# Edge-masked attention, normalization, relational mean aggregation and a gated normalized output

A Trainium2 kernel in raw Bass, and a series of changes to it. Each change is traced through the code, then its result is given.

The kernel streams 144 weight units through a ring of four slots in `raw`, `w_hi` and `w_lo`. The sync queue loads a unit, the Scalar engine writes its high part, and the Pool engine writes its low part, except unit 0, whose low part comes from the Vector engine. The Tensor engine forms each weight product from three matmuls on the high and low parts and accumulates in eight PSUM banks, which Scalar and Vector empty. Between the tiles the Vector engine builds one-hot columns of the edges, which the Tensor engine turns into masks and counts. Counted semaphores such as `lo_split`, `hi_split`, `unit_done`, `f_lo` and `oh_used` order the five queues, and several SBUF regions hold different tensors in turn.

## The inputs

The reference program's inputs, by name, type and shape:

~~~text
x: float32 [384, 1024]
src: int32 [6528]
dst: int32 [6528]
edge_type_5: int32 [6528]
edge_type_8: int32 [6528]
L0_gnn_edge_type_weights: float32 [4]
L0_gnn_wq: float32 [1024, 1024]
L0_gnn_bq: float32 [1024]
L0_gnn_wk: float32 [1024, 1024]
L0_gnn_bk: float32 [1024]
L0_gnn_wv: float32 [1024, 1024]
L0_gnn_bv: float32 [1024]
L0_gnn_wiq: float32 [1024, 1024]
L0_gnn_biq: float32 [1024]
L0_gnn_wik: float32 [1024, 1024]
L0_gnn_bik: float32 [1024]
L0_gnn_wiv: float32 [1024, 1024]
L0_gnn_biv: float32 [1024]
L0_gnn_wo: float32 [1024, 1024]
L0_gnn_bo: float32 [1024]
L1_gnn_weight: float32 [8, 1024, 1024]
L1_gnn_root: float32 [1024, 1024]
L1_gnn_bias: float32 [1024]
L1_gnn_w_gate: float32 [2048, 1024]
L1_gnn_b_gate: float32 [1024]
~~~

## The kernel

This version passes the check below. Parts that the changes do not touch are left out, as marked.

~~~python
import concourse.bass as bass
from concourse import mybir
from contextlib import ExitStack
F32 = mybir.dt.float32
F32R = mybir.dt.float32r
BF16 = mybir.dt.bfloat16
F16 = mybir.dt.float16
I32 = mybir.dt.int32
ALU = mybir.AluOpType
ACT = mybir.ActivationFunctionType
AX = mybir.AxisListType
P = 128
N = 384
NT = N // P
D = 1024
KT = D // P
H = 16
DH = D // H
E = 6528
EC = E // P
R = 8
EPS = 1e-5
HALF = 512
UNIT = KT * P
RING = 4
# ... lines 26 to 28 left out
U_WO = 6 * KT
U_ROOT = 7 * KT
U_REL = 8 * KT
U_GX = U_REL + R * KT
U_GU = U_GX + KT
UNITS = U_GU + KT
XC = 4
KEY_PIECES = KT - RING
OH = 3
DIGIT_BITS = 3
DIGIT_SLOTS = 4
DIGIT_LIMIT = float(2 ** (DIGIT_BITS * R))
HALVES = ((0, 27), (27, EC))
FIELD = 4096
FIELD_BITS = 12
ABSENT = -1e30
SCORE_SCALE = 1.0 / (DH ** 0.5)
def build(nc, x_nat, x_t, edges, keys_src, keys_dst, type_w, bias_f, bo, bias, b_gate, weights, out):
    ctx = ExitStack()
    with ctx:
# ... lines 49 to 51 left out
        def region(size):
            at = place[0]
            place[0] += (size + 31) // 32 * 32
            return at
        def sb(name, cols, dt, at=None, parts=P):
            size = cols * (2 if dt in (BF16, F16) else 4)
            if at is None:
                at = region(size)
            return nc.alloc_sbuf_tensor_at(name, [parts, cols], dt, offset=at)
# ... lines 61 to 63 left out
        ACTS = KT * N
# ... lines 65 to 90 left out
        digits = sb("digits", NT * N, I32, z1b + NT * N * 4)
        both_i = sb("both_i", 2 * N, I32, z1b)
        low_i = sb("low_i", N, I32, z1b + 2 * N * 4)
        high_i = sb("high_i", N, I32, z1b + 3 * N * 4)
        key_src = sb("key_src", E, I32, z2)
        key_row = sb("key_row", E, F32, z2)
        key_dst = sb("key_dst", E, I32, z2 + E * 4)
        t2_hi = sb("t2_hi", 2 * ACTS, F32R, z2)
        t2_lo = sb("t2_lo", 2 * ACTS, F32R, z2 + 2 * ACTS * 4)
        a_hi = sb("a_hi", R * NT * N, F32R, z2)
        ut_hi = sb("ut_hi", ACTS, F32R, z2)
        ut_lo = sb("ut_lo", ACTS, F32R, z2 + ACTS * 4)
        result = sb("result", ACTS, F32, z2 + 2 * ACTS * 4)
# ... lines 104 to 130 left out
        C_SRC, C_DST, C_CODE, C_REL = (i * EC for i in range(4))
# ... lines 132 to 151 left out
        bank = [ctx.enter_context(nc.psum_tensor(f"bank{i}", [P, HALF], F32)) for i in range(8)]
        def sem(name):
            return ctx.enter_context(nc.semaphore(name))
        raw_loaded = [sem(f"raw_loaded{j}") for j in range(RING)]
        hi_split = sem("hi_split")
        lo_split = sem("lo_split")
        unit_done = sem("unit_done")
        x_loaded = [sem(f"x_loaded{c}") for c in range(XC)]
        small_loaded = sem("small_loaded")
        keys_loaded = [sem(f"keys_loaded{c}") for c in range(KEY_PIECES)]
        const_made = sem("const_made")
        x_hi = sem("x_hi")
        x_ready = sem("x_ready")
        f_hi = sem("f_hi")
        f_lo = sem("f_lo")
        rows_cast = sem("rows_cast")
        cols_turned = sem("cols_turned")
        dve = sem("dve")
        oh_ready = sem("oh_ready")
        oh_used = sem("oh_used")
        digits_saved = sem("digits_saved")
        mask_read = sem("mask_read")
        digit_cut = sem("digit_cut")
        digit_taken = sem("digit_taken")
# ... lines 176 to 231 left out
        out_made = sem("out_made")
        stored = sem("stored")
        CODE0 = 4
        def used_after(n):
            half, p = divmod(n, 4)
            return 2 * EC + 4 * sum(b - a for a, b in HALVES[:half]) + (p + 1) * (HALVES[half][1] - HALVES[half][0])
        MASK_GROUPS = (0, 0, 0, 2, 2, 2, 2, 0)
        MASK_BEFORE_K2 = sum(MASK_GROUPS)
        assert (MASK_BEFORE_K2 + KT + 1) * OH == EC
        CNT_BANKS = 4
        def turned(t, half):
            return bank[(4 if t == 2 else 6) + half][:, :].rearrange("p (k n) -> p k n", k=KT // 2)
        def x1t_tile(x1t, t, half):
            return x1t[:, half * (ACTS // 2):(half + 1) * (ACTS // 2)]\
                .rearrange("p (k n) -> p k n", k=KT // 2)[:, :, t * P:(t + 1) * P]
        block = ctx.enter_context(nc.Block())
        @block.sync
        def _(sp):
            for c in range(XC):
                s = slice(c * ACTS // XC, (c + 1) * ACTS // XC)
                sp.dma_start(xt_raw[:, s], x_t[:, s]).then_inc(x_loaded[c], 16)
                if c == 0:
                    sp.dma_start(raw[:, 0:UNIT], weights[0]).then_inc(raw_loaded[0], 16)
            for j in range(1, RING):
                sp.dma_start(raw[:, j * UNIT:(j + 1) * UNIT], weights[j]).then_inc(raw_loaded[j], 16)
            sp.dma_start(bias_col[:, :], bias_f).then_inc(small_loaded, 16)
            sp.dma_start(erow_i[:, :], edges).then_inc(small_loaded, 16)
            sp.dma_start(tw[:, :], type_w.partition_broadcast(P)).then_inc(small_loaded, 16)
            def load(u, j):
                sp.wait_ge(lo_split, u - RING + 1)
                sp.dma_start(raw[:, j * UNIT:(j + 1) * UNIT],
                             weights[bass.ds(u, 1)].rearrange("a p n -> (a p) n")).then_inc(raw_loaded[j], 16)
            for u in range(RING, KT):
                load(u, u % RING)
                for dst, src in ((key_src, keys_src), (key_dst, keys_dst)):
                    piece = slice((u - RING) * E // KEY_PIECES, (u - RING + 1) * E // KEY_PIECES)
                    sp.dma_start(dst[:, piece], src[piece].partition_broadcast(P))\
                      .then_inc(keys_loaded[u - RING], 16)
            with sp.Fori(2, U_WO // RING + 1) as i:
                for j in range(RING):
                    load(i * RING + j, j)
            sp.wait_ge(score_done, H * NT)
            sp.dma_start(x1[:, :], x_nat).then_inc(xres_loaded, 16)
            sp.wait_ge(logit_made, H * NT)
            sp.dma_start(row_bias[:, :], bo.partition_broadcast(P)).then_inc(bo_loaded, 16)
            with sp.Fori(U_WO // RING + 1, U_REL // RING) as i:
                for j in range(RING):
                    load(i * RING + j, j)
            sp.wait_ge(xb_made, 1)
            sp.dma_start(row_bias[:, :], bias.partition_broadcast(P)).then_inc(rb_loaded, 16)
            with sp.Fori(U_REL // RING, UNITS // RING) as i:
                for j in range(RING):
                    load(i * RING + j, j)
            sp.wait_ge(u_made, 2 * NT)
            sp.dma_start(row_bias[:, :], b_gate.partition_broadcast(P)).then_inc(bg_loaded, 16)
            for t in range(NT):
                sp.wait_ge(out_made, t + 1)
                sp.dma_start(out[t], result[:, t * D:(t + 1) * D]).then_inc(stored, 16)
            sp.wait_ge(stored, 16 * NT)
        @block.gpsimd
        def _(pool):
            g = nc.gpsimd
            g.memset(ident[:, :], 0.0).then_inc(const_made, 1)
            g.memset(ones[:, :], 1.0).then_inc(const_made, 1)
            g.memset(nhalf[:, :], -0.5).then_inc(const_made, 1)
            g.iota(iota_i[:, :], pattern=[[1, N]], base=0, channel_multiplier=0).then_inc(const_made, 1)
            g.iota(erow_s[:, 0:P], pattern=[[0, P]], base=CODE0, channel_multiplier=4).then_inc(const_made, 1)
            pool.wait_ge(const_made, 5)
            g.affine_select(out=ident[:, :], in_=ident[:, :], compare_op=ALU.not_equal, fill=1.0, base=0,
                            pattern=[[-1, P]], channel_multiplier=1).then_inc(const_made, 1)
            g.affine_select(out=later[:, :], in_=ones[:, :], compare_op=ALU.is_gt, fill=0.0, base=0,
                            pattern=[[1, P]], channel_multiplier=-1).then_inc(const_made, 1)
            def split_lo(u, j):
                pool.wait_ge(hi_split, u + 1)
                s = slice(j * UNIT, (j + 1) * UNIT)
                g.tensor_tensor(w_lo[:, s], raw[:, s], w_hi[:, s], ALU.subtract).then_inc(lo_split, 1)
            pool.wait_ge(lo_split, 1)
            for j in range(1, RING):
                split_lo(j, j)
            with pool.Fori(1, U_WO // RING + 1) as i:
                for j in range(RING):
                    split_lo(i * RING + j, j)
            for h in range(H):
                b = h % 3
                pool.wait_ge(rsum, h + 1)
                for t in range(NT):
                    s = slice(t * N, (t + 1) * N)
                    r = sm[:, 12 * b + 9 + t:12 * b + 10 + t]
                    g.tensor_scalar(prob[b][:, s], prob[b][:, s], r, 1.0, ALU.mult, ALU.mult).then_inc(prob_ready, 1)
            with pool.Fori(U_WO // RING + 1, U_ROOT // RING) as i:
                for j in range(RING):
                    split_lo(i * RING + j, j)
            for j in range(RING // 2):
                split_lo(U_ROOT + j, j)
            def inv_std(n):
                pool.wait_ge(var_made, n + 1)
                t = n % NT
                g.tensor_tensor(rstd[:, t:t + 1], vare[:, t:t + 1], nhalf[:, t:t + 1],
                                ALU.pow).then_inc(rstd_made, 1)
            for t in range(NT):
                inv_std(t)
            for j in range(RING // 2, RING):
                split_lo(U_ROOT + j, j)
            with pool.Fori(U_ROOT // RING + 1, UNITS // RING) as i:
                for j in range(RING):
                    split_lo(i * RING + j, j)
            for t in range(NT):
                inv_std(NT + t)
        @block.scalar
        def _(act):
            a = nc.scalar
            def split_hi(u, j, i):
                act.wait_ge(raw_loaded[j], 16 * (i + 1))
                s = slice(j * UNIT, (j + 1) * UNIT)
                a.activation(w_hi[:, s], raw[:, s], ACT.Copy).then_inc(hi_split, 1)
            def split_unit(u):
                if u < UNITS:
                    if u >= RING:
                        act.wait_ge(unit_done, u - RING + 1)
                    split_hi(u, u % RING, u // RING)
            for c in range(XC):
# ... lines 353 to 363 left out
            def split_next(first_round, j, lead=0):
                act.wait_ge(raw_loaded[j % RING], (first_round + (j - lead) // RING + 2) * 16)
                s = slice(j % RING * UNIT, (j % RING + 1) * UNIT)
                a.activation(w_hi[:, s], raw[:, s], ACT.Copy).then_inc(hi_split, 1)
            with act.Fori(0, 3) as i:
                for j in range(KT):
                    u = i * KT + j
                    act.wait_ge(unit_done, u + 1)
                    a.activation(t1_hi[:, bass.ds(u * N, N)], bank[j % RING][:, 0:N], ACT.Identity,
                                 bias=bias_col[:, bass.ds(u, 1)]).then_inc(f_hi, 1)
                    split_next(i * 2, j)
            with act.Fori(0, 2) as i:
                for j in range(KT):
                    u = i * KT + j
                    act.wait_ge(unit_done, u + U_F2 + 1)
                    a.activation(t2_hi[:, bass.ds(u * N, N)], bank[j % RING][:, 0:N], ACT.Identity,
                                 bias=bias_col[:, bass.ds(u + U_F2, 1)]).then_inc(f_hi, 1)
# ... lines 381 to 383 left out
            for n in range(2 * NT):
                if n // 2 < NT - 1:
                    act.wait_ge(v_summed, n // 2 + 1)
                else:
                    act.wait_ge(unit_done, U_WO)
                a.activation(v2_hi[:, n * HALF:(n + 1) * HALF], bank[n][:, :], ACT.Copy).then_inc(v_hi, 1)
            for u in range(U_WO + RING - 2, U_WO + RING):
                split_unit(u)
            def softmax(h):
                b = h % 3
                act.wait_ge(negmax, h + 1)
                if h >= 3:
                    act.wait_ge(p_turned, NT * (h - 2))
                for t in range(NT):
                    s = slice((h % 2 * NT + t) * N, (h % 2 * NT + t + 1) * N)
                    a.activation(prob[b][:, t * N:(t + 1) * N], logit[:, s], ACT.Exp, scale=SCORE_SCALE,
                                 bias=sm[:, 12 * b + 3 + t:12 * b + 4 + t],
                                 accum_out=sm[:, 12 * b + 6 + t:12 * b + 7 + t]).then_inc(exp_done, 1)
            def take_pt(h):
                b = h % 2
                for m in range(NT):
                    act.wait_ge(p_turned, NT * h + m + 1)
                    if h >= 2 and m == 0:
                        act.wait_ge(pv_done, h - 1)
                    s = slice((b * NT + m) * N, (b * NT + m + 1) * N)
                    a.activation(pt_hi[:, s], bank[4 + m][:, 0:N], ACT.Copy).then_inc(pt_hi_made, 1)
            def take_o(h):
                act.wait_ge(pv_done, h + 1)
                q = slice(DH * (h % 2), DH * (h % 2) + DH)
                s = slice(h // 2 * N, (h // 2 + 1) * N)
                a.activation(o_hi[q, s], bank[7][q, 0:N], ACT.Identity,
                             bias=bias_col[q, 5 * KT + h // 2:5 * KT + h // 2 + 1]).then_inc(o_hi_made, 1)
# ... lines 416 to 433 left out
            def take_x1t(t):
                for half in range(2):
                    act.wait_ge(x1_turned, 2 * t + half + 1)
                    a.activation(x1t_tile(x1t_hi, t, half), turned(t, half), ACT.Copy).then_inc(x1t_hi_made, 1)
# ... lines 438 to 453 left out
                a.activation(rcount[:, r * N:(r + 1) * N], bank[2 + r % CNT_BANKS][:, 0:N],
                             ACT.Copy).then_inc(cnt_taken, 1)
            for t in range(1, NT):
                take_x1t(t)
            for u in range(U_ROOT + RING - 1, U_REL + RING - 1):
                split_unit(u)
                if u == U_ROOT + RING:
                    a.activation(x1h_hi[:, :], x1[:, :], ACT.Copy).then_inc(x1h_hi_made, 1)
            def take_mean(n, k):
                act.wait_ge(mean_scaled, n + 1)
                act.wait_ge(unit_done, n + (U_REL - 1))
                b = k % 2
                a.activation(mean_hi[:, b * N:(b + 1) * N], bank[6 + b][:, 0:N],
                             ACT.Copy).then_inc(mean_hi_made, 1)
            with act.Fori(0, R) as r:
                for k in range(KT):
                    n = r * KT + k
                    take_mean(n, k)
                    act.wait_ge(unit_done, n + U_REL)
                    split_next(r * 2 + U_REL // RING, k + RING - 1, RING)
            act.wait_ge(unit_done, U_GX)
            split_unit(U_GX + RING - 1)
            for k in range(KT):
# ... lines 477 to 488 left out
        def _(v):
            d = nc.vector
            chained = [0]
            def after(ins):
                chained[0] += 1
                ins.then_inc(dve, 1)
                v.wait_ge(dve, chained[0])
            d.memset(dup_junk[:, :], 0.0).then_inc(f_lo, RING)
            d.memset(sm[:, :], 0.0).then_inc(oh_used, OH)
            d.memset(rstd[:, :], 0.0).then_inc(mean_ready, 1)
            for c in range(XC):
                s = slice(c * ACTS // XC, (c + 1) * ACTS // XC)
                v.wait_ge(x_hi, c + 1)
                d.tensor_tensor(xt_lo[:, s], xt_raw[:, s], xt_hi[:, s], ALU.subtract).then_inc(x_ready, 1)
                if c == 0:
                    v.wait_ge(hi_split, 1)
                    d.tensor_tensor(w_lo[:, 0:UNIT], raw[:, 0:UNIT], w_hi[:, 0:UNIT],
                                    ALU.subtract).then_inc(lo_split, 1)
            v.wait_ge(small_loaded, 48)
            v.wait_ge(const_made, 5)
# ... lines 509 to 518 left out
            v.wait_ge(tw_act, 1)
            d.tensor_scalar(tw2[:, :], tw2[:, :], 1.0, None, ALU.add).then_inc(tw_dve, 1)
            v.wait_ge(tw_act, 2)
            v.wait_ge(tw_dve, 2)
# ... lines 523 to 531 left out
            power8 = w_digit[:, :].bitcast(F32)
            def take_tile(u, j):
                v.wait_ge(f_hi, u + 1)
                d.scalar_tensor_tensor(t1_lo[:, bass.ds(u * N, N)], bank[j % RING][:, 0:N],
                                       bias_col[:, bass.ds(u, 1)], t1_hi[:, bass.ds(u * N, N)],
                                       ALU.add, ALU.subtract).then_inc(f_lo, 1)
            for u in range(KT):
                take_tile(u, u)
                if u >= RING:
                    v.wait_ge(keys_loaded[u - RING], 2 * 16)
                    s = slice((u - RING) * E // KEY_PIECES, (u - RING + 1) * E // KEY_PIECES)
                    after(d.scalar_tensor_tensor(key_row[:, s], key_src[:, s], float(N), key_dst[:, s],
                                                 ALU.mult, ALU.add))
            def find_later(c):
                d.scalar_tensor_tensor(dup_junk[:, :], key_row[:, bass.ds(c * P, P)],
                                       key_col[:, bass.ds(c, 1)], later[:, :],
                                       ALU.is_equal, ALU.mult, accum_out=dup[:, bass.ds(c, 1)])\
                 .then_inc(dve, 1)
            def one_hots(c, n, slot, w, w_at):
                v.wait_ge(oh_used, n + 1)
                s = slice(slot * N, (slot + 1) * N)
                d.tensor_scalar(src_oh[:, s], iota16[:, :], cols[:, bass.ds(c + C_SRC, 1)], None,
                                ALU.is_equal).then_inc(oh_ready, 1)
                d.tensor_scalar(dst_oh[:, s], iota16[:, :], cols[:, bass.ds(c + C_DST, 1)],
                                w[:, bass.ds(c + w_at, 1)], ALU.is_equal, ALU.mult).then_inc(oh_ready, 1)
            chained0 = chained[0]
            with v.Fori(1, 3) as i:
                for j in range(KT):
                    c0 = i * (OH * KT) + (j - KT) * OH
                    for c in range(OH):
                        one_hots(c0 + c, c0 + c, c, power8, 0)
                    take_tile(i * KT + j, j)
                    for c in range(OH):
                        v.wait_ge(dve, c0 + (c + chained0))
                        find_later(c0 + c)
            chained[0] += 2 * OH * KT
            for c in range(2 * OH * KT, EC):
                one_hots(c, c, c % OH, power8, 0)
                v.wait_ge(dve, chained[0])
                find_later(c)
                chained[0] += 1
            v.wait_ge(dve, chained[0])
            after(d.scalar_tensor_tensor(w_code[:, :], dup[:, :], 0.0, cols[:, C_CODE:C_CODE + EC],
                                         ALU.is_equal, ALU.mult))
            def take_tile2(u, j):
                v.wait_ge(f_hi, u + (U_F2 + 1))
                d.scalar_tensor_tensor(t2_lo[:, bass.ds(u * N, N)], bank[j % RING][:, 0:N],
                                       bias_col[:, bass.ds(u + U_F2, 1)],
                                       t2_hi[:, bass.ds(u * N, N)],
                                       ALU.add, ALU.subtract).then_inc(f_lo, 1)
            for j in range(KT):
                if j == 2:
# ... lines 584 to 590 left out
            with v.Fori(0, KT // RING) as i:
                for j in range(RING):
                    for c in range(OH):
                        n = i * (RING * OH) + ((MASK_BEFORE_K2 + j) * OH + c)
                        one_hots(n, n + EC, c, w_code, 0)
                    take_tile2(i * RING + (KT + j), j)
            for n in range(EC - OH, EC):
                one_hots(n, EC + n, n % OH, w_code, 0)
            v.wait_ge(oh_used, OH + 2 * EC)
            for t in range(NT):
                s = slice(t * N, (t + 1) * N)
                d.tensor_scalar(m_code[:, s], bank[4 + t][:, 0:N].bitcast(I32), 23, None,
                                ALU.logical_shift_right).then_inc(mask_read, 1)
            v.wait_ge(mask_read, NT)
# ... lines 605 to 620 left out
            def take_v_lo(n):
                s = slice(n * HALF, (n + 1) * HALF)
                v.wait_ge(v_hi, n + 1)
                d.tensor_tensor(v2_lo[:, s], bank[n][:, :], v2_hi[:, s],
                                ALU.subtract).then_inc(v_ready, 1)
            def logits(h):
                b = h % 3
# ... lines 628 to 637 left out
                d.tensor_scalar(sm[:, 12 * b + 3:12 * b + 6], sm[:, 12 * b:12 * b + 3], -SCORE_SCALE, None,
                                ALU.mult).then_inc(negmax, 1)
            def sums(h):
                b = h % 3
                v.wait_ge(exp_done, NT * (h + 1))
                d.reciprocal(sm[:, 12 * b + 9:12 * b + 12], sm[:, 12 * b + 6:12 * b + 9]).then_inc(rsum, 1)
            def take_pt_lo(h):
                b = h % 2
                for m in range(NT):
                    v.wait_ge(pt_hi_made, NT * h + m + 1)
                    s = slice((b * NT + m) * N, (b * NT + m + 1) * N)
                    d.tensor_tensor(pt_lo[:, s], bank[4 + m][:, 0:N], pt_hi[:, s],
                                    ALU.subtract).then_inc(pt_ready, 1)
            def take_o_lo(h):
                v.wait_ge(o_hi_made, h + 1)
                q = slice(DH * (h % 2), DH * (h % 2) + DH)
                s = slice(h // 2 * N, (h // 2 + 1) * N)
                d.scalar_tensor_tensor(o_lo[q, s], bank[7][q, 0:N], bias_col[q, 5 * KT + h // 2:5 * KT + h // 2 + 1],
                                       o_hi[q, s], ALU.add, ALU.subtract).then_inc(o_ready, 1)
            for n in range(4):
                take_v_lo(n)
# ... lines 659 to 684 left out
            d.tensor_copy(dup_junk[:, 0:1], sm[:, 0:1]).then_inc(xb_made, 1)
            def row_stats(t, half, src):
                after(d.bn_stats(stats[:, 12 * t + 6 * half:12 * t + 6 * half + 6],
                                 src[:, t * D + half * HALF:t * D + (half + 1) * HALF]))
            def norm_stats(t):
                after(d.bn_aggr(mv[:, 2 * t:2 * t + 2], stats[:, 12 * t:12 * t + 12]))
                d.tensor_scalar(vare[:, t:t + 1], mv[:, 2 * t + 1:2 * t + 2], EPS, None,
                                ALU.add).then_inc(var_made, 1)
            def apply_norm(t):
                v.wait_ge(rstd_made, t + 1)
                s = slice(t * D, (t + 1) * D)
                d.tensor_scalar(x1[:, s], x1[:, s], mv[:, 2 * t:2 * t + 1], rstd[:, t:t + 1],
                                ALU.subtract, ALU.mult).then_inc(x1_made, 1)
            def take_x1t_lo(t):
                for half in range(2):
                    v.wait_ge(x1t_hi_made, 2 * t + half + 1)
                    d.tensor_tensor(x1t_tile(x1t_lo, t, half), turned(t, half), x1t_tile(x1t_hi, t, half),
                                    ALU.subtract).then_inc(x1t_ready, 1)
            for t in range(NT):
                if t < NT - 1:
                    v.wait_ge(wo_summed, t + 1)
                else:
                    v.wait_ge(unit_done, U_ROOT)
                for half in range(2):
                    s = slice(t * D + half * HALF, t * D + (half + 1) * HALF)
                    d.tensor_tensor(x1[:, s], bank[2 * t + half][:, :], x1[:, s], ALU.add).then_inc(res_made, 1)
                v.wait_ge(res_made, 2 * (t + 1))
                for half in range(2):
# ... lines 713 to 723 left out
            def general_counts():
                waited = [0]
                def then(ins):
                    waited[0] += 1
                    ins.then_inc(general, 1)
                    v.wait_ge(general, waited[0])
                for p in range(R // 2):
                    weight = w_rel[:, p * EC:(p + 1) * EC]
                    rel = cols[:, C_REL:C_REL + EC]
                    then(d.tensor_scalar(weight, rel, float(2 * p + 1), float(FIELD), ALU.is_equal, ALU.mult))
                    then(d.scalar_tensor_tensor(weight, rel, float(2 * p), weight, ALU.is_equal, ALU.add))
                def decode(n):
                    half, p = divmod(n, 4)
                    for t in range(NT):
                        m = n * NT + t
                        v.wait_ge(hist_cast, m + 1)
                        both = both_i[:, (m % 2) * N:(m % 2 + 1) * N]
                        then(d.tensor_scalar(low_i[:, :], both, FIELD - 1, None, ALU.bitwise_and))
                        d.tensor_scalar(high_i[:, :], both, FIELD_BITS, None, ALU.logical_shift_right)\
                         .then_inc(hist_decoded, 1)
                        v.wait_ge(hist_decoded, m + 1)
                        for r, part in ((2 * p, low_i), (2 * p + 1, high_i)):
                            q = a_cnt[:, (r * NT + t) * N:(r * NT + t + 1) * N]
                            if half == 0:
                                ins = d.tensor_copy(q, part[:, :])
                            else:
                                ins = d.tensor_tensor(q, q, part[:, :], ALU.add)
                            then(ins)
                used = 2 * EC
                for n in range(8):
                    half, p = divmod(n, 4)
                    c0, c1 = HALVES[half]
                    with v.Fori(0, (c1 - c0) // OH) as i:
                        for j in range(OH):
                            one_hots(i * OH + (c0 + j), i * OH + (used + j), j, w_rel, p * EC)
                    used += c1 - c0
                    if n >= 1:
                        decode(n - 1)
                decode(7)
                d.memset(dup_junk[:, 0:1], 0.0).then_inc(a_made, 1)
                v.wait_ge(a_hi_made, 1)
                d.tensor_tensor(a_lo[:, :], a_cnt[:, :], a_hi[:, :], ALU.subtract).then_inc(a_ready, 1)
            v.wait_ge(counted_made, 1)
            stands = v.value_load(counted[0:1, 0:1], min_val=0, max_val=1)
            with v.If(stands == 0):
                general_counts()
            for t in range(1, NT):
                take_x1t_lo(t)
            v.wait_ge(cnt_taken, R)
            after(d.tensor_scalar(rcount[:, :], rcount[:, :], 1.0, None, ALU.max))
            d.reciprocal(rcount[:, :], rcount[:, :]).then_inc(rc_made, 1)
            v.wait_ge(x1h_hi_made, 1)
            d.tensor_tensor(x1h_lo[:, :], x1[:, :], x1h_hi[:, :], ALU.subtract).then_inc(x1h_ready, 1)
            v.wait_ge(rc_made, 1)
            with v.Fori(0, R) as r:
                for k in range(KT):
                    n = r * KT + (k + 1)
                    b = k % 2
                    v.wait_ge(agg_done, n)
                    d.tensor_tensor(bank[6 + b][:, 0:N], bank[6 + b][:, 0:N], rcount[:, bass.ds(r * N, N)],
                                    ALU.mult).then_inc(mean_scaled, 1)
                    v.wait_ge(mean_hi_made, n)
                    d.tensor_tensor(mean_lo[:, b * N:(b + 1) * N], bank[6 + b][:, 0:N],
                                    mean_hi[:, b * N:(b + 1) * N], ALU.subtract).then_inc(mean_ready, 1)
            v.wait_ge(rb_loaded, 16)
            for n in range(2 * NT):
                if n // 2 < NT - 1:
                    v.wait_ge(u_summed, n // 2 + 1)
                else:
                    v.wait_ge(unit_done, U_GX)
                s = slice(n * HALF, (n + 1) * HALF)
                d.tensor_tensor(u_nat[:, s], bank[n][:, :], row_bias[:, (n % 2) * HALF:(n % 2 + 1) * HALF],
                                ALU.add).then_inc(u_made, 1)
            for k in range(KT):
                v.wait_ge(ut_hi_made, k + 1)
                s = slice(k * N, (k + 1) * N)
                d.tensor_tensor(ut_lo[:, s], bank[6 + k % 2][:, 0:N], ut_hi[:, s],
                                ALU.subtract).then_inc(ut_ready, 1)
            v.wait_ge(unit_done, U_GX)
            after(d.tensor_tensor(x1[:, :], x1h_hi[:, :], x1h_lo[:, :], ALU.add))
            v.wait_ge(bg_loaded, 16)
            for t in range(NT):
                s = slice(t * D, (t + 1) * D)
                v.wait_ge(tanh_made, t + 1)
                after(d.tensor_tensor(gated[:, s], gated[:, s], x1[:, s], ALU.subtract))
                after(d.tensor_tensor(fixed[:, s], gated[:, s], row_bias[:, :], ALU.mult))
                after(d.scalar_tensor_tensor(fixed[:, s], x1[:, s], 2.0, fixed[:, s], ALU.mult, ALU.add))
            for t in range(NT):
                for half in range(2):
                    s = slice(t * D + half * HALF, t * D + (half + 1) * HALF)
                    v.wait_ge(z_summed, 2 * t + half + 1)
                    after(d.tensor_tensor(result[:, s], bank[2 * t + half][:, :], gated[:, s], ALU.mult))
                    after(d.tensor_tensor(result[:, s], result[:, s], fixed[:, s], ALU.add))
                    row_stats(t, half, result)
                norm_stats(t)
                s = slice(t * D, (t + 1) * D)
                v.wait_ge(rstd_made, NT + t + 1)
                d.tensor_scalar(result[:, s], result[:, s], mv[:, 2 * t:2 * t + 1], rstd[:, t:t + 1],
                                ALU.subtract, ALU.mult).then_inc(out_made, 1)
        @block.tensor
        def _(pe):
            mm = nc.tensor.matmul
            def three(dst, l_hi, l_lo, r_hi, r_lo, start, stop):
                mm(dst, l_hi, r_hi, start=start, stop=False)
                mm(dst, l_hi, r_lo, start=False, stop=False)
                return mm(dst, l_lo, r_hi, start=False, stop=stop)
            def f_unit(u, j, src_hi, src_lo, at, piecewise=False, halfway=None):
                pe.wait_ge(lo_split, u + 1)
                for k in range(KT):
                    if halfway and k == KT // 2:
                        halfway()
                    if piecewise and k % (KT // XC) == 0:
                        pe.wait_ge(x_ready, k // (KT // XC) + 1)
                    w = slice((j % RING) * UNIT + k * P, (j % RING) * UNIT + (k + 1) * P)
                    m = bass.ds(at + k * N, N)
                    last = three(bank[j % RING][:, 0:N], w_hi[:, w], w_lo[:, w], src_hi[:, m], src_lo[:, m],
                                 k == 0, k == KT - 1)
                last.then_inc(unit_done, 1)
            pe.wait_ge(f_lo, 1)
            f_unit(0, 0, xt_hi, xt_lo, 0, piecewise=True)
            pe.wait_ge(rows_cast, 4)
            pe.wait_ge(const_made, 7)
            for n in range(4):
                nc.tensor.transpose(bank[7][:, n * EC:(n + 1) * EC], erow_f[:, n * P:(n + 1) * P],
                                    ident[0:EC, 0:EC]).then_inc(cols_turned, 1)
            for j in range(1, KT):
                pe.wait_ge(f_lo, j + 1)
                f_unit(j, j, xt_hi, xt_lo, 0)
            def chunk(n, slot, start, stop, first=4):
                pe.wait_ge(oh_ready, (n + 1) * 2)
                m = slice(slot * N, (slot + 1) * N)
                for t in range(NT):
                    last = mm(bank[first + t][:, 0:N], src_oh[:, slot * N + t * P:slot * N + (t + 1) * P],
                              dst_oh[:, m], start=start, stop=stop)
                last.then_inc(oh_used, 1)
# ... lines 859 to 873 left out
                def mask_chunks():
                    for n in groups.pop(0):
                        if n == 0:
                            pe.wait_ge(digits_saved, NT)
                        chunk(EC + n, n % OH, n == 0, False)
# ... lines 879 to 891 left out
            def scores(h):
                q = slice(DH * (h % 2), DH * (h % 2) + DH)
                for t in range(NT):
# ... lines 895 to 902 left out
                    three(bank[m % 4][:, 0:N], t2_hi[q, sq], t2_lo[q, sq], t2_hi[q, sk], t2_lo[q, sk],
                          True, True).then_inc(score_done, 1)
            def turn_p(h):
                b = h % 3
# ... lines 907 to 917 left out
            def weigh_v(h):
                b = h % 2
                if h >= 1:
                    pe.wait_ge(o_ready, h)
                for m in range(NT):
                    pe.wait_ge(pt_ready, NT * h + m + 1)
                    sv = slice(m * D + h // 2 * P, m * D + (h // 2 + 1) * P)
                    s = slice((b * NT + m) * N, (b * NT + m + 1) * N)
                    last = three(bank[7][:, 0:N], v2_hi[:, sv], v2_lo[:, sv], pt_hi[:, s], pt_lo[:, s],
                                 m == 0, m == NT - 1)
                last.then_inc(pv_done, 1)
            def n_tile(w0, l_hi, l_lo, at, t, start, stop):
                s = slice(at + t * P, at + (t + 1) * P)
                for half in range(2):
                    w = slice(w0 + half * HALF, w0 + (half + 1) * HALF)
                    last = three(bank[2 * t + half][:, :], l_hi[:, s], l_lo[:, s], w_hi[:, w],
                                 w_lo[:, w], start, stop)
                return last
            def n_unit(u, l_hi, l_lo, k, start, stop, wait_tile=None, at=0):
                pe.wait_ge(lo_split, u + 1)
                for t in range(NT):
                    if wait_tile:
                        wait_tile(t)
                    last = n_tile(u % RING * UNIT, l_hi, l_lo, at + k * N, t, start, stop)
                last.then_inc(unit_done, 1)
            for t in range(NT):
                if t < NT - 1:
                    pe.wait_ge(f_lo, U_V2 + RING - 2 + 2 * t)
                else:
                    pe.wait_ge(mask_read, NT)
                for k in range(2):
                    if t == 0:
                        pe.wait_ge(lo_split, U_V2 + k + 1)
                    last = n_tile(k * UNIT, t1_hi, t1_lo, 2 * ACTS + k * N, t, k == 0, False)
                    if t == NT - 1:
                        last.then_inc(unit_done, 1)
                if t == 0:
                    for n in range(EC - OH, EC):
                        chunk(EC + n, n % OH, False, n == EC - 1)
            for k in range(2, KT - 2):
                n_unit(U_V2 + k, t1_hi, t1_lo, k, False, False, at=2 * ACTS)
            for t in range(NT):
                for k in range(KT - 2, KT):
                    if t == 0:
                        pe.wait_ge(lo_split, U_V2 + k + 1)
                    last = n_tile(k % RING * UNIT, t1_hi, t1_lo, 2 * ACTS + k * N, t, False, k == KT - 1)
                    if t == NT - 1 and k < KT - 1:
                        last.then_inc(unit_done, 1)
                last.then_inc(v_summed if t < NT - 1 else unit_done, 1)
            for i in range(H + 4):
                if i < H:
                    scores(i)
                else:
                    k = i - H
                    pe.wait_ge(logit_made, NT * H)
                    pe.wait_ge(o_ready, 2 * k + 2)
                    pe.wait_ge(lo_split, U_WO + k + 1)
                    n_tile(k * UNIT, o_hi, o_lo, k * N, 0, k == 0, False)
                if 3 <= i < H + 3:
# ... lines 977 to 982 left out
            for k in range(4):
                n_tile(k * UNIT, o_hi, o_lo, k * N, 2, k == 0, False).then_inc(unit_done, 1)
            for k in range(4, KT - 2):
                pe.wait_ge(o_ready, 2 * k + 2)
                n_unit(U_WO + k, o_hi, o_lo, k, False, False)
            pe.wait_ge(o_ready, H)
            for t in range(NT):
                for k in range(KT - 2, KT):
                    if t == 0:
                        pe.wait_ge(lo_split, U_WO + k + 1)
                    last = n_tile(k % RING * UNIT, o_hi, o_lo, k * N, t, False, k == KT - 1)
                    if t == NT - 1 and k < KT - 1:
                        last.then_inc(unit_done, 1)
                last.then_inc(wo_summed if t < NT - 1 else unit_done, 1)
                if t == 0:
                    pe.wait_ge(digit_taken, R)
                    mm(bank[7][:, 0:R], ones[:, :], digit_sum[:, :], start=True, stop=True).then_inc(total_made, 1)
            def turn_x1(t):
                pe.wait_ge(x1_made, t + 1)
                for half in range(2):
                    for q in range(KT // 2):
                        k = half * (KT // 2) + q
                        last = nc.tensor.transpose(turned(t, half)[:, q, :], x1[:, t * D + k * P:t * D + (k + 1) * P],
                                                   ident[:, :])
                    last.then_inc(x1_turned, 1)
# ... lines 1008 to 1010 left out
            def count(r, with_lo):
                if r >= CNT_BANKS:
                    pe.wait_ge(cnt_taken, r - CNT_BANKS + 1)
                dst = bank[2 + r % CNT_BANKS][:, 0:N]
                for t in range(NT):
                    m = slice((r * NT + t) * N, (r * NT + t + 1) * N)
                    last = mm(dst, ones_r[:, :], a_hi[:, m], start=t == 0, stop=t == NT - 1 and not with_lo)
                if with_lo:
                    for t in range(NT):
                        m = slice((r * NT + t) * N, (r * NT + t + 1) * N)
                        last = mm(dst, ones_r[:, :], a_lo[:, m], start=False, stop=t == NT - 1)
                last.then_inc(cnt_summed, 1)
# ... lines 1023 to 1063 left out
            def sum_edges(k, at, with_lo):
                dst = bank[6 + k % 2][:, 0:N]
                for s_ in range(NT):
                    s = slice(s_ * D + k * P, s_ * D + (k + 1) * P)
                    m = slice(at + s_ * N, at + (s_ + 1) * N) if isinstance(at, int) else bass.ds(at + s_ * N, N)
                    mm(dst, x1h_hi[:, s], a_hi[:, m], start=s_ == 0, stop=False)
                    if with_lo:
                        mm(dst, x1h_hi[:, s], a_lo[:, m], start=False, stop=False)
                    last = mm(dst, x1h_lo[:, s], a_hi[:, m], start=False, stop=s_ == NT - 1)
                last.then_inc(agg_done, 1)
            def relations(with_lo):
                def aggregate(n, k, at):
                    pe.wait_ge(mean_ready, n)
                    sum_edges(k, at, with_lo)
                def weigh_mean(n, k):
                    pe.wait_ge(mean_ready, n + 2)
                    pe.wait_ge(lo_split, n + (U_REL + 1))
                    for t in range(NT):
                        last = n_tile(k % RING * UNIT, mean_hi, mean_lo, k % 2 * N, t, False, False)
                    last.then_inc(unit_done, 1)
# ... lines 1084 to 1134 left out
def kernel(**inputs):
# ... lines 1136 to 1142 left out
    def f_order(w):
        return w.reshape(kt, p, kt, p).transpose(0, 3, 2, 1).reshape(kt, p, d)
    def n_order(w):
        return w.reshape(kt, p, d)
# ... lines 1147 to 1164 left out
    args = [nc.dram_tensor(k, v.shape, mybir.dt.from_np(v.dtype), kind="ExternalInput").ap()
            for k, v in arrays.items()]
    out = nc.dram_tensor("out_dram", (nt, p, d), mybir.dt.float32, kind="ExternalOutput").ap()
# ... lines 1168 to 1171 left out
~~~

## The check

Each version is built for the chip and then run in the instruction-level simulator with its race detector on. The run must end, and the outputs must be finite and agree with the reference within bounds. A version can fail by a data race (a PSUM bank conflict among them), a semaphore race, a deadlock, NaN or inf, wrong values, a read of memory that it has not written, or a refusal by the build. The simulator fills memory that was never written with NaN and refuses most reads of bytes that still belong to an earlier tile.

## Change 1, to the kernel above

~~~diff
--- before.py
+++ after.py
@@ -235,9 +235,9 @@
         def used_after(n):
             half, p = divmod(n, 4)
             return 2 * EC + 4 * sum(b - a for a, b in HALVES[:half]) + (p + 1) * (HALVES[half][1] - HALVES[half][0])
-        MASK_GROUPS = (0, 0, 0, 2, 2, 2, 2, 0)
+        MASK_GROUPS = (0, 0, 0, 2, 2, 2, 2, 1)
         MASK_BEFORE_K2 = sum(MASK_GROUPS)
-        assert (MASK_BEFORE_K2 + KT + 1) * OH == EC
+        assert (MASK_BEFORE_K2 + KT) * OH == EC
         CNT_BANKS = 4
         def turned(t, half):
             return bank[(4 if t == 2 else 6) + half][:, :].rearrange("p (k n) -> p k n", k=KT // 2)
@@ -305,7 +305,6 @@
                 pool.wait_ge(hi_split, u + 1)
                 s = slice(j * UNIT, (j + 1) * UNIT)
                 g.tensor_tensor(w_lo[:, s], raw[:, s], w_hi[:, s], ALU.subtract).then_inc(lo_split, 1)
-            pool.wait_ge(lo_split, 1)
             for j in range(1, RING):
                 split_lo(j, j)
             with pool.Fori(1, U_WO // RING + 1) as i:
@@ -594,8 +593,6 @@
                         n = i * (RING * OH) + ((MASK_BEFORE_K2 + j) * OH + c)
                         one_hots(n, n + EC, c, w_code, 0)
                     take_tile2(i * RING + (KT + j), j)
-            for n in range(EC - OH, EC):
-                one_hots(n, EC + n, n % OH, w_code, 0)
             v.wait_ge(oh_used, OH + 2 * EC)
             for t in range(NT):
                 s = slice(t * N, (t + 1) * N)
@@ -940,22 +937,13 @@
                         wait_tile(t)
                     last = n_tile(u % RING * UNIT, l_hi, l_lo, at + k * N, t, start, stop)
                 last.then_inc(unit_done, 1)
-            for t in range(NT):
+            def v2_tile_free(t):
                 if t < NT - 1:
                     pe.wait_ge(f_lo, U_V2 + RING - 2 + 2 * t)
                 else:
                     pe.wait_ge(mask_read, NT)
-                for k in range(2):
-                    if t == 0:
-                        pe.wait_ge(lo_split, U_V2 + k + 1)
-                    last = n_tile(k * UNIT, t1_hi, t1_lo, 2 * ACTS + k * N, t, k == 0, False)
-                    if t == NT - 1:
-                        last.then_inc(unit_done, 1)
-                if t == 0:
-                    for n in range(EC - OH, EC):
-                        chunk(EC + n, n % OH, False, n == EC - 1)
-            for k in range(2, KT - 2):
-                n_unit(U_V2 + k, t1_hi, t1_lo, k, False, False, at=2 * ACTS)
+            for k in range(KT - 2):
+                n_unit(U_V2 + k, t1_hi, t1_lo, k, k == 0, False, v2_tile_free if k == 0 else None, 2 * ACTS)
             for t in range(NT):
                 for k in range(KT - 2, KT):
                     if t == 0:
~~~

The change moves the last group of mask chunks into `MASK_GROUPS`, runs the first V2 units through `n_unit` with `v2_tile_free`, and removes the Pool queue's opening wait on `lo_split`. Two things are to be checked: whether every count of `lo_split` that `f_unit` waits for implies that its own unit of `w_lo` is written, and whether `one_hots` and `chunk` handle all EC mask chunks in the same order.

`f_unit(0, 0, ...)` waits `pe.wait_ge(lo_split, u + 1)`, a count of 1, and then reads unit 0 of `w_lo`. Two engines raise `lo_split`. Vector does so for unit 0, after `x_hi` 1 and `hi_split` 1. Pool does so from unit 1 on, and `split_lo(1, 1)` waits only for `hi_split` 2. That count says that Scalar has written two units of `w_hi`; it says nothing of Vector. As the Trainium skill's architecture page states, engines synchronize only through semaphores.

So Pool can finish unit 1 while Vector is still on unit 0, and `lo_split` reaches 1 through Pool. `f_unit(0)` then reads a unit not yet written. On the sync queue `load(4, 0)` waits for the same count of 1; it passes too and overwrites `raw[:, 0:UNIT]`, which Vector still has to read.

The mask chunks do balance: the groups sum to 9, which is 27 chunks, and the `take_tile2` loop makes n = 27 to 50, 51 in all. What decides is the count of 1 on `lo_split`, which either engine can supply.

Verdict: it fails with a semaphore race.

Result: the version failed with a semaphore race.

~~~text
SemaphoreRace: Pool (I-324) increments semaphore 105:lo_split from 1 to 2 and is not ordered after SP (I-146)'s wait for it >= 1, which can be met by DVE (I-1399) (incremented it to 1) and also by this update: on hardware the wait may pass after either.
~~~

## Change 2, to the kernel above

This one passes the check and is taken as given; a later change starts from it.

~~~diff
--- before.py
+++ after.py
@@ -33,7 +33,8 @@
 U_GU = U_GX + KT
 UNITS = U_GU + KT
 XC = 4
-KEY_PIECES = KT - RING
+WARM_UP = 28
+KEY_PIECES = 4
 OH = 3
 DIGIT_BITS = 3
 DIGIT_SLOTS = 4
~~~

## Change 3, on top of change 2

~~~diff
--- before.py
+++ after.py
@@ -161,12 +161,14 @@
         small_loaded = sem("small_loaded")
         keys_loaded = [sem(f"keys_loaded{c}") for c in range(KEY_PIECES)]
         const_made = sem("const_made")
+        warm_zeros = sem("warm_zeros")
         x_hi = sem("x_hi")
         x_ready = sem("x_ready")
         f_hi = sem("f_hi")
         f_lo = sem("f_lo")
         rows_cast = sem("rows_cast")
         cols_turned = sem("cols_turned")
+        dup_found = sem("dup_found")
         dve = sem("dve")
         oh_ready = sem("oh_ready")
         oh_used = sem("oh_used")
@@ -262,13 +264,13 @@
                 sp.wait_ge(lo_split, u - RING + 1)
                 sp.dma_start(raw[:, j * UNIT:(j + 1) * UNIT],
                              weights[bass.ds(u, 1)].rearrange("a p n -> (a p) n")).then_inc(raw_loaded[j], 16)
-            for u in range(RING, KT):
+            for u in range(RING, RING + 2 * KEY_PIECES):
                 load(u, u % RING)
-                for dst, src in ((key_src, keys_src), (key_dst, keys_dst)):
-                    piece = slice((u - RING) * E // KEY_PIECES, (u - RING + 1) * E // KEY_PIECES)
-                    sp.dma_start(dst[:, piece], src[piece].partition_broadcast(P))\
-                      .then_inc(keys_loaded[u - RING], 16)
-            with sp.Fori(2, U_WO // RING + 1) as i:
+                c, half = divmod(u - RING, 2)
+                piece = slice(c * E // KEY_PIECES, (c + 1) * E // KEY_PIECES)
+                dst, src = ((key_src, keys_src), (key_dst, keys_dst))[half]
+                sp.dma_start(dst[:, piece], src[piece].partition_broadcast(P)).then_inc(keys_loaded[c], 16)
+            with sp.Fori(2 + 2 * KEY_PIECES // RING - 1, U_WO // RING + 1) as i:
                 for j in range(RING):
                     load(i * RING + j, j)
             sp.wait_ge(score_done, H * NT)
@@ -285,10 +287,11 @@
                     load(i * RING + j, j)
             sp.wait_ge(u_made, 2 * NT)
             sp.dma_start(row_bias[:, :], b_gate.partition_broadcast(P)).then_inc(bg_loaded, 16)
-            for t in range(NT):
-                sp.wait_ge(out_made, t + 1)
-                sp.dma_start(out[t], result[:, t * D:(t + 1) * D]).then_inc(stored, 16)
-            sp.wait_ge(stored, 16 * NT)
+            for n in range(2 * NT):
+                sp.wait_ge(out_made, n + 1)
+                sp.dma_start(out[n // 2][:, n % 2 * HALF:(n % 2 + 1) * HALF],
+                             result[:, n * HALF:(n + 1) * HALF]).then_inc(stored, 16)
+            sp.wait_ge(stored, 16 * 2 * NT)
         @block.gpsimd
         def _(pool):
             g = nc.gpsimd
@@ -494,9 +497,11 @@
                 chained[0] += 1
                 ins.then_inc(dve, 1)
                 v.wait_ge(dve, chained[0])
+            d.memset(src_oh[:, 0:N], 0.0).then_inc(warm_zeros, 1)
             d.memset(dup_junk[:, :], 0.0).then_inc(f_lo, RING)
             d.memset(sm[:, :], 0.0).then_inc(oh_used, OH)
             d.memset(rstd[:, :], 0.0).then_inc(mean_ready, 1)
+            d.memset(dup[:, :], 0.0).then_inc(dup_found, 1)
             for c in range(XC):
                 s = slice(c * ACTS // XC, (c + 1) * ACTS // XC)
                 v.wait_ge(x_hi, c + 1)
@@ -819,8 +824,10 @@
                 norm_stats(t)
                 s = slice(t * D, (t + 1) * D)
                 v.wait_ge(rstd_made, NT + t + 1)
-                d.tensor_scalar(result[:, s], result[:, s], mv[:, 2 * t:2 * t + 1], rstd[:, t:t + 1],
-                                ALU.subtract, ALU.mult).then_inc(out_made, 1)
+                for half in range(2):
+                    s = slice(t * D + half * HALF, t * D + (half + 1) * HALF)
+                    d.tensor_scalar(result[:, s], result[:, s], mv[:, 2 * t:2 * t + 1], rstd[:, t:t + 1],
+                                    ALU.subtract, ALU.mult).then_inc(out_made, 1)
         @block.tensor
         def _(pe):
             mm = nc.tensor.matmul
@@ -840,6 +847,10 @@
                     last = three(bank[j % RING][:, 0:N], w_hi[:, w], w_lo[:, w], src_hi[:, m], src_lo[:, m],
                                  k == 0, k == KT - 1)
                 last.then_inc(unit_done, 1)
+            pe.wait_ge(warm_zeros, 1)
+            with pe.Fori(0, WARM_UP // 4):
+                for _ in range(4):
+                    mm(bank[7][:, 0:N], src_oh[:, 0:P], src_oh[:, 0:N], start=True, stop=True)
             pe.wait_ge(f_lo, 1)
             f_unit(0, 0, xt_hi, xt_lo, 0, piecewise=True)
             pe.wait_ge(rows_cast, 4)
~~~

The change spreads the key loads over eight weight loads, stores the output in halves, clears `dup`, and adds warm-up matmuls on zeros. Two things are to be checked: whether each `keys_loaded` wait in the vector loop can be met while `load` waits on `lo_split`, and whether `src_oh` and `bank[7]` are ordered between the warm-up matmuls and their other users.

Piece c of the keys comes with loads 4 + 2c and 5 + 2c, 16 each on `keys_loaded[c]`. Vector waits for 32 on piece u - 4 after `take_tile(u, u)`, so it needs `load(2u - 3)`, which waits for `lo_split` 2u - 6: 2, 4, 6, 8 for u = 4 to 7. `take_tile(u, u)` waits for `f_hi` u + 1, which follows `unit_done` u + 1, and `f_unit(u)` had waited for `lo_split` u + 1: 5, 6, 7, 8. Each count is already there. Units 4 to 11 are loaded here, and the `Fori` starts at 3, unit 12.

Vector's first instruction clears `src_oh[:, 0:N]`, and the 28 matmuls wait for `warm_zeros`. `one_hots` rewrites `src_oh` only after `f_hi` 8, hence after `unit_done` 8; the Trainium skill's TensorE page states that matmuls complete in program order, so the warm-up reads are over. The `bank[7]` transposes follow on the same engine, and the warm-up left only zeros there.

`out_made` rises six times for six waits, and `stored` reaches 96, the final wait.

Verdict: it passes the check.

Result: the version passed the check.

## Change 4, on top of change 3

~~~diff
--- before.py
+++ after.py
@@ -95,7 +95,9 @@
         high_i = sb("high_i", N, I32, z1b + 3 * N * 4)
         key_src = sb("key_src", E, I32, z2)
         key_row = sb("key_row", E, F32, z2)
-        key_dst = sb("key_dst", E, I32, z2 + E * 4)
+        KEYS = E // KEY_PIECES
+        key_dst = [sb(f"key_dst{c}", KEYS, I32, z2 + (E + c * KEYS) * 4 if c < KEY_PIECES - 1 else z1 + 2 * ACTS * 4)
+                   for c in range(KEY_PIECES)]
         t2_hi = sb("t2_hi", 2 * ACTS, F32R, z2)
         t2_lo = sb("t2_lo", 2 * ACTS, F32R, z2 + 2 * ACTS * 4)
         a_hi = sb("a_hi", R * NT * N, F32R, z2)
@@ -268,8 +270,10 @@
                 load(u, u % RING)
                 c, half = divmod(u - RING, 2)
                 piece = slice(c * E // KEY_PIECES, (c + 1) * E // KEY_PIECES)
-                dst, src = ((key_src, keys_src), (key_dst, keys_dst))[half]
-                sp.dma_start(dst[:, piece], src[piece].partition_broadcast(P)).then_inc(keys_loaded[c], 16)
+                if half == 0:
+                    sp.dma_start(key_src[:, piece], keys_src[piece].partition_broadcast(P)).then_inc(keys_loaded[c], 16)
+                else:
+                    sp.dma_start(key_dst[c][:, :], keys_dst[piece].partition_broadcast(P)).then_inc(keys_loaded[c], 16)
             with sp.Fori(2 + 2 * KEY_PIECES // RING - 1, U_WO // RING + 1) as i:
                 for j in range(RING):
                     load(i * RING + j, j)
@@ -541,18 +545,20 @@
                 d.scalar_tensor_tensor(t1_lo[:, bass.ds(u * N, N)], bank[j % RING][:, 0:N],
                                        bias_col[:, bass.ds(u, 1)], t1_hi[:, bass.ds(u * N, N)],
                                        ALU.add, ALU.subtract).then_inc(f_lo, 1)
+            def make_keys(c):
+                v.wait_ge(keys_loaded[c], 2 * 16)
+                s = slice(c * E // KEY_PIECES, (c + 1) * E // KEY_PIECES)
+                after(d.scalar_tensor_tensor(key_row[:, s], key_src[:, s], float(N), key_dst[c][:, :],
+                                             ALU.mult, ALU.add))
             for u in range(KT):
                 take_tile(u, u)
-                if u >= RING:
-                    v.wait_ge(keys_loaded[u - RING], 2 * 16)
-                    s = slice((u - RING) * E // KEY_PIECES, (u - RING + 1) * E // KEY_PIECES)
-                    after(d.scalar_tensor_tensor(key_row[:, s], key_src[:, s], float(N), key_dst[:, s],
-                                                 ALU.mult, ALU.add))
+            make_keys(0)
             def find_later(c):
+                v.wait_ge(dup_found, c + 1)
                 d.scalar_tensor_tensor(dup_junk[:, :], key_row[:, bass.ds(c * P, P)],
                                        key_col[:, bass.ds(c, 1)], later[:, :],
                                        ALU.is_equal, ALU.mult, accum_out=dup[:, bass.ds(c, 1)])\
-                 .then_inc(dve, 1)
+                 .then_inc(dup_found, 1)
             def one_hots(c, n, slot, w, w_at):
                 v.wait_ge(oh_used, n + 1)
                 s = slice(slot * N, (slot + 1) * N)
@@ -560,23 +566,23 @@
                                 ALU.is_equal).then_inc(oh_ready, 1)
                 d.tensor_scalar(dst_oh[:, s], iota16[:, :], cols[:, bass.ds(c + C_DST, 1)],
                                 w[:, bass.ds(c + w_at, 1)], ALU.is_equal, ALU.mult).then_inc(oh_ready, 1)
-            chained0 = chained[0]
-            with v.Fori(1, 3) as i:
-                for j in range(KT):
-                    c0 = i * (OH * KT) + (j - KT) * OH
-                    for c in range(OH):
-                        one_hots(c0 + c, c0 + c, c, power8, 0)
-                    take_tile(i * KT + j, j)
-                    for c in range(OH):
-                        v.wait_ge(dve, c0 + (c + chained0))
-                        find_later(c0 + c)
-            chained[0] += 2 * OH * KT
+            def tile_and_chunks(u, c0, j):
+                for c in range(OH):
+                    one_hots(c0 + c, c0 + c, c, power8, 0)
+                take_tile(u, j)
+                for c in range(OH):
+                    find_later(c0 + c)
+            for j in range(KT):
+                tile_and_chunks(KT + j, j * OH, j)
+                if 1 <= j < KEY_PIECES:
+                    make_keys(j)
+            with v.Fori(0, KT // RING) as i:
+                for j in range(RING):
+                    tile_and_chunks(i * RING + (2 * KT + j), i * (RING * OH) + (KT + j) * OH, j)
             for c in range(2 * OH * KT, EC):
                 one_hots(c, c, c % OH, power8, 0)
-                v.wait_ge(dve, chained[0])
                 find_later(c)
-                chained[0] += 1
-            v.wait_ge(dve, chained[0])
+            v.wait_ge(dup_found, EC + 1)
             after(d.scalar_tensor_tensor(w_code[:, :], dup[:, :], 0.0, cols[:, C_CODE:C_CODE + EC],
                                          ALU.is_equal, ALU.mult))
             def take_tile2(u, j):
@@ -775,11 +781,11 @@
                 general_counts()
             for t in range(1, NT):
                 take_x1t_lo(t)
+            v.wait_ge(x1h_hi_made, 1)
+            d.tensor_tensor(x1h_lo[:, :], x1[:, :], x1h_hi[:, :], ALU.subtract).then_inc(x1h_ready, 1)
             v.wait_ge(cnt_taken, R)
             after(d.tensor_scalar(rcount[:, :], rcount[:, :], 1.0, None, ALU.max))
             d.reciprocal(rcount[:, :], rcount[:, :]).then_inc(rc_made, 1)
-            v.wait_ge(x1h_hi_made, 1)
-            d.tensor_tensor(x1h_lo[:, :], x1[:, :], x1h_hi[:, :], ALU.subtract).then_inc(x1h_ready, 1)
             v.wait_ge(rc_made, 1)
             with v.Fori(0, R) as r:
                 for k in range(KT):
@@ -814,6 +820,10 @@
                 after(d.tensor_tensor(gated[:, s], gated[:, s], x1[:, s], ALU.subtract))
                 after(d.tensor_tensor(fixed[:, s], gated[:, s], row_bias[:, :], ALU.mult))
                 after(d.scalar_tensor_tensor(fixed[:, s], x1[:, s], 2.0, fixed[:, s], ALU.mult, ALU.add))
+            v.wait_ge(hi_split, UNITS)
+            v.wait_ge(lo_split, UNITS - 1)
+            s = slice((RING - 1) * UNIT, RING * UNIT)
+            d.tensor_tensor(w_lo[:, s], raw[:, s], w_hi[:, s], ALU.subtract).then_inc(lo_split, 1)
             for t in range(NT):
                 for half in range(2):
                     s = slice(t * D + half * HALF, t * D + (half + 1) * HALF)
~~~

The change splits `key_dst` into four buffers, the last in `z1`, delays `make_keys`, orders `find_later` by `dup_found`, moves the `x1h_lo` subtraction ahead of the `rcount` work, and adds a split of the last `w_lo` unit to the Vector queue. Two things are to be checked: whether the bytes of `key_dst[3]` are free from its DMA until `make_keys(3)` reads them, and whether `find_later` reads only `key_row` columns that `make_keys` has written.

Both halves of piece 3 add 16 to `keys_loaded[3]`; `make_keys(3)` waits for 32, and `after` waits for its completion. What else lies at `z1 + 2 * ACTS * 4` is declared in lines left out. `find_later(c)` reads columns up to 128(c + 1). Chunks 0 to 11 end at 1536, inside piece 0's 1632, and all pieces are made after tile j = 3, before chunk 12.

What decides is `w_lo`. Pool's last loop still runs `Fori(15, 36)`, units 60 to 143, so Pool itself writes unit 143 into slot 3 and brings `lo_split` to 144. Vector now writes slot 3 as well, after `hi_split` 144 and `lo_split` 143.

The Tensor engine's loop over the last units is left out, but every printed product waits for `lo_split` at its unit's number plus 1, which is 144 for unit 143, so Pool's increment alone lets the matmuls read slot 3. No wait holds Vector's write until those reads end; `z_summed` comes only afterwards. Both writers subtract the same operands, so the values are equal; the race rule is what breaks. That the count of 144 can now also come from Vector is a second fault, but Vector's increment comes only when that write completes.

Verdict: it fails with a data race.

Result: the version failed with a data race.

~~~text
RaceCondition: Single-core race (core 0)
WRITE(w_lo_51) without proper synchronization with prior op READ(w_lo_51) which is PE instruction #3998, but this WRITE is only synchronized with PE instructions through #3987.
Prior Instruction I-8222 :  PE Matmult out=[dt.float32@bank0_set:[[512, 128], [1, 512]]] in=[dt.float32r@w_lo_51_set+3072:[[4096, 128], [1, 512]], dt.float32r@ut_hi_86_set+2688:[[3072, 128], [1, 128]]] start_tensor_calc=False stop_tensor_calc=False tile_size=(128, 128) tile_position=(0, 0) 
Current Instruction I-3827 : DVE TensorTensor wait:S[lo_split]>=143 out=[dt.float32r@w_lo_51_set+3072:[[4096, 128], [1, 1024]]] in=[dt.float32@raw_49_set+3072:[[4096, 128], [1, 1024]], dt.float32r@w_hi_50_set+3072:[[4096, 128], [1, 1024]]] op=AluOpType.subtract  update:S[lo_split]++1
~~~
